# Embedding lookups, pairwise feature dot products and a three-layer perceptron

A Trainium2 kernel in raw Bass, and a series of changes to it. Each change is traced through the code, then its result is given.

For 512 samples in four tiles of 128, GpSimd gathers rows of 14 tables (and one more for tile 3) by indirect DMA, and TensorE transposes them through the two banks of `ring`, from which ScalarE copies them into `emb`. The other 12 tables are looked up by matmul: ScalarE writes the distance of each id from the partition number into `far`, ScalarE and VectorE turn it into one-hot chunks in four `onehot` slots, and TensorE multiplies them with the `hi` and `lo` parts of the table in `acc`. The `gram` matmuls then form all feature products of a tile, VectorE transposes and picks the pairs, and three layers follow. ScalarE, VectorE and TensorE each walk the same list `ORDER`, and counting semaphores such as `oh_used`, `emb_turned` and `gram_done` order their accesses.

## The inputs

The reference program's inputs, by name, type and shape:

~~~text
r_bottom_output: float32 [512, 128]
ids: int32 [512, 26]
tbl_0: float32 [125000, 128]
tbl_1: float32 [1000, 128]
tbl_2: float32 [1000, 128]
tbl_3: float32 [12500, 128]
tbl_4: float32 [1000, 128]
tbl_5: float32 [12500, 128]
tbl_6: float32 [12500, 128]
tbl_7: float32 [12500, 128]
tbl_8: float32 [1250, 128]
tbl_9: float32 [12500, 128]
tbl_10: float32 [12500, 128]
tbl_11: float32 [12500, 128]
tbl_12: float32 [1250, 128]
tbl_13: float32 [1250, 128]
tbl_14: float32 [12500, 128]
tbl_15: float32 [1250, 128]
tbl_16: float32 [1000, 128]
tbl_17: float32 [1000, 128]
tbl_18: float32 [1000, 128]
tbl_19: float32 [1250, 128]
tbl_20: float32 [1000, 128]
tbl_21: float32 [1000, 128]
tbl_22: float32 [1250, 128]
tbl_23: float32 [1250, 128]
tbl_24: float32 [1000, 128]
tbl_25: float32 [1000, 128]
W_top1: float32 [479, 512]
b_top1: float32 [512]
W_top2: float32 [512, 256]
b_top2: float32 [256]
W_top3: float32 [256, 1]
~~~

## The kernel

This version passes the check below.

~~~python
from contextlib import ExitStack
import concourse.bass as bass
from concourse import mybir
F32 = mybir.dt.float32
F32R = mybir.dt.float32r
I32 = mybir.dt.int32
I16 = mybir.dt.int16
ALU = mybir.AluOpType
ACT = mybir.ActivationFunctionType
B = 512
D = 128
TABLES = 26
NF = TABLES + 1
LANES = 128
TILES = B // LANES
Q = 4
QP = 32
FP = 28
U = LANES // Q
LOOKED_UP = [1, 2, 4, 8, 16, 17, 18, 12, 20, 21, 24, 25]
LONG = [8, 12]
NL = len(LOOKED_UP)
GATHERED = [i for i in range(TABLES) if i not in LOOKED_UP]
NG = len(GATHERED)
SLOTS = [i + 1 for i in GATHERED + LOOKED_UP] + [0]
GROUP = 4
GROUPS = [range(a, min(a + GROUP, NG)) for a in range(0, NG, GROUP)]
TURNS = len(GROUPS)
FIRST_TILES = 3
KP = 128
KCS = (8, 10)
MAX_KC = max(KCS)
MAX_HALF = MAX_KC // 2
DELTAS = NF // 2
ZG = 9
ZC = NF // ZG
ZK = ZG * DELTAS
H1, H2 = 512, 256
M1, M2 = H1 // 128, H2 // 128
UNIT = 16
UNITS = U // UNIT
BANKS = 2
GPS = 2
TOP = 4
LOOK = 4
WARM_UP = 3
WARM_ON = 2
OH_RING = 4
PARTS = 2
PART = B // PARTS
HL_RING = 2
LAST = TILES - 1
RAW_RING = 4
FIRST = 4
FAR_RING = 3
SECOND = (4, 6, 8)
def turns_of(t):
    return TURNS + (t >= FIRST_TILES)
def group(t, g):
    return range(NG, NG + 1) if g == TURNS else GROUPS[g]
def looked_up(j):
    return FIRST_TILES * LANES if j == 0 else B
def slot_of(j):
    return NG + j
def chunks(j):
    return KCS[1] if LOOKED_UP[j] in LONG else KCS[0]
def work_order():
    order = []
    behind = {2: (0, 0), 3: (0, 1), 5: (0, 2), 6: (0, 3), 7: (1, 0), 8: (1, 1)}
    order += [("compare", 0, 0)]
    for j in range(NL - 2):
        order += [("compare", j + 1, 0), ("look", j, 0)]
        if j in behind:
            order.append(("turn", *behind[j]))
    order.append(("compare", NL - 1, 0))
    order += [("part", NL - 2, 0), ("turn", 1, 2), ("part", NL - 2, 1), ("part", NL - 1, 0), ("turn", 1, 3),
              ("part", NL - 1, 1), ("bottom", 0, 0), ("bottom", 0, 1), ("gram", 0, (0, 12)), ("turn", 2, 0),
              ("part", NL - 2, 2), ("part", NL - 2, 3), ("gram", 0, (12, 32)), ("turn", 2, 1), ("part", NL - 1, 2),
              ("part", NL - 1, 3), ("gram", 1, (0, 12)), ("pairs", 0, 0), ("bottom", 1, 0), ("turn", 2, 2), ("l1", 0, 0),
              ("l1", 0, 1), ("gram", 1, (12, 32)), ("bottom", 1, 1), ("l1", 0, 2), ("l1", 0, 3), ("turn", 2, 3),
              ("l2", 0, 0), ("pairs", 1, 0), ("gram", 2, (0, 12)), ("turn", 3, 0), ("l1", 1, 0), ("bottom", 2, 0),
              ("gram", 2, (12, 16)), ("turn", 3, 1), ("l1", 1, 1), ("l1", 1, 2), ("gram", 2, (16, 32)), ("l1", 1, 3),
              ("l2", 1, 0), ("turn", 3, 2), ("bottom", 2, 1), ("turn", 3, 3), ("pairs", 2, 0), ("turn", 3, 4), ("gram", 3, (0, 20)),
              ("l1", 2, 0), ("l1", 2, 1), ("l1", 2, 2), ("gram", 3, (20, 32)), ("l1", 2, 3), ("l2", 2, 0),
              ("pairs", 3, 0), ("bottom", 3, 0), ("bottom", 3, 1), ("l1", 3, 0), ("l1", 3, 1), ("l1", 3, 2),
              ("l1", 3, 3), ("l2", 3, 0), ("l2", 3, 1), ("columns", 0, 0), ("l3", 3, 0)]
    return order
ORDER = work_order()
USES = [s for s in ORDER if s[0] in ("turn", "pairs", "l2", "columns", "l3")]
def bank(step, i, part=0):
    return USES.index((step, i, part)) % BANKS
def top_bank(n):
    return GPS + (n + 2) % TOP
def look_bank(j):
    return (j - NL + 2) % LOOK
def spread_bank(j):
    return LOOK + j if j < 2 else look_bank(j)
def part_bank(j, samples):
    return look_bank(j) + 2 * samples
def paired(j):
    return j % 2 == 1
def by_act(j):
    return 2 if j in SECOND else 1
def act_made(j):
    return sum(by_act(i) for i in range(j))
def turn_count(t, g):
    return TURNS * t + g + 1
def tower(nc, bottom, ids, ids_t, ids_16, tables, looked, w1, b1, w2, b2, b2_row, w3, w3_row, out):
    ctx = ExitStack()
    with ctx:
        def sb(name, shape, dt=F32):
            return ctx.enter_context(nc.sbuf_tensor(name, shape, dt))
        def sem(name):
            return ctx.enter_context(nc.semaphore(name))
        with (nc.sbuf_tensor("ids_b", [128, NL - FIRST, B], I16) as ids_b, nc.sbuf_tensor("far", [KP, FAR_RING, B], F32) as far,
              nc.sbuf_tensor("away", [KP, B], F32) as away, nc.sbuf_tensor("idt_h", [NL, B], I16) as idt_h,
              nc.sbuf_tensor("idt_i", [NL, B], I32) as idt_i, nc.sbuf_tensor("idt", [128, B], F32R) as idt,
              nc.sbuf_tensor("pick", [128, FIRST], F32R) as pick):
            pass
        pairs = sb("pairs", [128, 2, NF - 1 + DELTAS, QP])
        zt = sb("zt", [ZK, 2, ZC, LANES])
        h1 = sb("h1", [128, 2, M1, LANES])
        h2 = sb("h2", [128, M2, LANES])
        biased = sb("biased", [128, H2])
        weighted = sb("weighted", [128, H2])
        z = sb("z", [128, NF * DELTAS])
        y = sb("y", [128, LAST])
        y_rows = sb("y_rows", [LAST, LANES])
        y_last = sb("y_last", [1, LANES])
        ids_sb = sb("ids_sb", [128, TILES * TABLES], I32)
        bot = sb("bot", [128, B])
        rows = sb("rows", [128, TILES, NG + 1, D])
        emb = sb("emb", [128, TILES, LANES, FP])
        raw = sb("raw", [KP, RAW_RING, MAX_KC * D])
        hi = sb("hi", [KP, HL_RING, MAX_KC * D], F32R)
        lo = sb("lo", [KP, HL_RING, MAX_KC * D], F32R)
        onehot = sb("onehot", [KP, OH_RING, MAX_HALF, B], F32R)
        row_i = sb("row_i", [KP, 1], I32)
        scrap = sb("scrap", [KP, 1])
        neg_row = sb("neg_row", [KP, 1])
        neg_second = sb("neg_second", [KP, 1])
        ident = sb("ident", [128, 128])
        w1z = sb("w1z", [ZK, ZC, H1])
        w1b = sb("w1b", [128, H1])
        w2_sb = sb("w2_sb", [128, M1, H2])
        w3_sb = sb("w3_sb", [128, M2])
        b1_sb = sb("b1_sb", [128, M1])
        b2_sb = sb("b2_sb", [128, M2])
        w3_rows = sb("w3_rows", [128, H2])
        b2_rows = sb("b2_rows", [128, H2])
        ring = ctx.enter_context(nc.psum_tensor("ring", [128, BANKS, 512], F32))
        acc = ctx.enter_context(nc.psum_tensor("acc", [128, GPS + TOP, 512], F32))
        ids_in = sem("ids_in")
        bot_in = sem("bot_in")
        w1z_in = sem("w1z_in")
        w2_in = sem("w2_in")
        w1b_in = sem("w1b_in")
        first_raw_in = sem("first_raw_in")
        raw_in = [sem(f"raw_in{k}") for k in range(RAW_RING)]
        rows_in = [[sem(f"rows_in{t}_{g}") for g in range(turns_of(t))] for t in range(TILES)]
        out_done = sem("out_done")
        ident_set = sem("ident_set")
        ones_set = sem("ones_set")
        row_set = sem("row_set")
        row_ready = sem("row_ready")
        second_set = sem("second_set")
        hi_ready = sem("hi_ready")
        lo_ready = sem("lo_ready")
        idb_in = [sem(f"idb_in{k}") for k in range((NL - FIRST) // 2)]
        idt_in = sem("idt_in")
        idt_zero = sem("idt_zero")
        idt_ready = sem("idt_ready")
        idt_stored = sem("idt_stored")
        pick_ready = sem("pick_ready")
        first_ready = sem("first_ready")
        ids_spread = sem("ids_spread")
        far_ready = sem("far_ready")
        away_ready = sem("away_ready")
        oh_dve = sem("oh_dve")
        oh_first = sem("oh_first")
        oh_act = sem("oh_act")
        oh_late = sem("oh_late")
        oh_used = sem("oh_used")
        part_done = sem("part_done")
        emb_part = sem("emb_part")
        turned = sem("turned")
        emb_look = sem("emb_look")
        emb_bot = sem("emb_bot")
        emb_turned = sem("emb_turned")
        gram_done = sem("gram_done")
        pairs_ready = sem("pairs_ready")
        z_ready = sem("z_ready")
        pairs_done = sem("pairs_done")
        zt_ready = sem("zt_ready")
        l1_done = sem("l1_done")
        h1_ready = sem("h1_ready")
        l2_done = sem("l2_done")
        h2_act = sem("h2_act")
        h2_dve = sem("h2_dve")
        h2_biased = sem("h2_biased")
        y_ready = sem("y_ready")
        y_turned = sem("y_turned")
        y_copied = sem("y_copied")
        l3_done = sem("l3_done")
        y_last_ready = sem("y_last_ready")
        block = ctx.enter_context(nc.Block())
        @block.sync
        def _(sp):
            def load_rows(j, c0, c1, landed):
                table = looked[j]
                sp.dma_start(raw[:, j % RAW_RING, c0 * D:c1 * D], table[:, c0 * D:c1 * D]).then_inc(landed, 16)
            def load_ids(k):
                sp.dma_start(ids_b[:, 2 * k:2 * k + 2, :].rearrange("p j b -> p (j b)"),
                             ids_16[FIRST + 2 * k:FIRST + 2 * k + 2, :].rearrange("j b -> (j b)").unsqueeze(0)
                             .broadcast_to([128, 2 * B])).then_inc(idb_in[k], 16)
            sp.dma_start(idt_i[:], ids_t).then_inc(idt_in, 16)
            load_rows(0, 0, chunks(0) // 2, first_raw_in)
            load_rows(0, chunks(0) // 2, chunks(0), raw_in[0])
            load_rows(1, 0, chunks(1), raw_in[1])
            sp.wait_ge(first_raw_in, 16)
            load_rows(2, 0, chunks(2), raw_in[2])
            sp.wait_ge(raw_in[0], 16)
            load_rows(3, 0, chunks(3), raw_in[3])
            sp.wait_ge(idt_stored, 16)
            load_ids(0)
            for j in range(RAW_RING, NL):
                sp.wait_ge(lo_ready, 2 * (j - RAW_RING + 1))
                load_rows(j, 0, chunks(j), raw_in[j % RAW_RING])
                if j % 2 and (j - 3) // 2 < len(idb_in):
                    load_ids((j - 3) // 2)
                if j == NL // 2 - 2:
                    sp.dma_start(bot[:], bottom).then_inc(bot_in, 16)
            sp.wait_ge(oh_used, 2 * (NL - 4))
            sp.dma_start(w1b[:], w1[ZC * ZK:, :]).then_inc(w1b_in, 16)
            sp.dma_start(b1_sb[:], b1).then_inc(w1z_in, 16)
            sp.dma_start(b2_sb[:], b2).then_inc(w2_in, 16)
            sp.dma_start(w3_sb[:], w3).then_inc(w2_in, 16)
            sp.dma_start(b2_rows[:], b2_row.broadcast_to([128, H2])).then_inc(w2_in, 16)
            sp.dma_start(w3_rows[:], w3_row.broadcast_to([128, H2])).then_inc(w2_in, 16)
            sp.dma_start(w1z[:, 0, :], w1[0:ZK, :]).then_inc(w1z_in, 16)
            sp.wait_ge(oh_used, 2 * (NL - 3))
            for c in range(1, ZC):
                sp.dma_start(w1z[:, c, :], w1[c * ZK:(c + 1) * ZK, :]).then_inc(w1z_in, 16)
            sp.wait_ge(oh_used, 2 * (NL - 3) + 1)
            sp.dma_start(w2_sb[:], w2.rearrange("(c k) n -> k c n", c=M1)).then_inc(w2_in, 16)
            sp.wait_ge(y_copied, 1)
            sp.dma_start(out[0:LAST * LANES, :].rearrange("(t p) o -> t (p o)", p=LANES), y_rows[:]).then_inc(out_done, 16)
            sp.wait_ge(y_last_ready, 1)
            sp.dma_start(out[LAST * LANES:, :].rearrange("b o -> o b"), y_last[:]).then_inc(out_done, 16)
            sp.wait_ge(out_done, 16 * 2)
        @block.gpsimd
        def _(pool):
            nc.gpsimd.iota(row_i[:], pattern=[[1, 1]], base=0, channel_multiplier=1).then_inc(row_set, 1)
            pool.wait_ge(ones_set, 1)
            nc.gpsimd.affine_select(out=ident[:], in_=ident[:], compare_op=ALU.is_equal, fill=0.0, base=0,
                                    pattern=[[-1, 128]], channel_multiplier=1).then_inc(ident_set, 1)
            pool.wait_ge(ids_in, 16)
            for t in range(TILES):
                for g in range(turns_of(t)):
                    for slot in group(t, g):
                        table = (GATHERED + LOOKED_UP)[slot]
                        col = t * TABLES + table
                        nc.gpsimd.indirect_dma_start(
                            out=rows[:, t, slot, :], out_offset=None, in_=tables[table],
                            in_offset=bass.IndirectOffsetOnAxis(ap=ids_sb[:, col:col + 1], axis=0),
                        ).then_inc(rows_in[t][g], 16)
        @block.scalar
        def _(act):
            def split(j, half=0):
                if j >= HL_RING:
                    act.wait_ge(oh_used, 2 * (j - HL_RING + 1))
                if j == 0:
                    each = chunks(0) // 2 * D
                    act.wait_ge(raw_in[0] if half else first_raw_in, 16)
                    part = slice(half * each, (half + 1) * each)
                    nc.scalar.copy(hi[:, 0, part], raw[:, 0, part]).then_inc(hi_ready, 1)
                    return
                act.wait_ge(raw_in[j % RAW_RING], 16 * (j // RAW_RING + 1))
                nc.scalar.copy(hi[:, j % HL_RING, 0:chunks(j) * D], raw[:, j % RAW_RING, 0:chunks(j) * D]
                               ).then_inc(hi_ready, 2)
            def difference(j):
                if j < FIRST:
                    act.wait_ge(ids_spread, j + 1)
                    of = acc[0:KP, spread_bank(j), 0:looked_up(j)]
                else:
                    act.wait_ge(idb_in[(j - FIRST) // 2], 16)
                    of = ids_b[0:KP, j - FIRST, :]
                if j >= FAR_RING:
                    act.wait_ge(oh_dve, 2 * (j - FAR_RING + 1))
                nc.scalar.activation(far[:, j % FAR_RING, 0:looked_up(j)], of, ACT.Abs,
                                     bias=neg_row[:]).then_inc(far_ready, 1)
            act.dma_start(ids_sb[:], ids).then_inc(ids_in, 16)
            act.wait_ge(row_ready, 1)
            act.wait_ge(second_set, 1)
            nc.scalar.activation(scrap[:], neg_row[:], ACT.Abs)
            for step, t, part in ORDER:
                if step == "compare":
                    if t == 0:
                        difference(0)
                        act.wait_ge(idt_ready, 1)
                        act.dma_start(ids_16, idt_h[:]).then_inc(idt_stored, 16)
                        split(0, 0)
                    n = 2 * t
                    act.wait_ge(far_ready, t + 1)
                    if n >= OH_RING:
                        act.wait_ge(oh_used, n - OH_RING + 1)
                    nc.scalar.activation(onehot[:, n % OH_RING, 0, 0:looked_up(t)], far[:, t % FAR_RING, 0:looked_up(t)],
                                         ACT.Relu, bias=1.0, scale=-1.0).then_inc(oh_act, 1)
                    if t == 0:
                        split(0, 1)
                        difference(1)
                    if 0 < t < HL_RING:
                        split(t)
                    if by_act(t) > 1:
                        if SECOND.index(t):
                            act.wait_ge(oh_act, act_made(t))
                        nc.scalar.activation(away[:], far[:, t % FAR_RING, :], ACT.Abs,
                                             bias=neg_second[:]).then_inc(away_ready, 1)
                        act.wait_ge(away_ready, SECOND.index(t) + 1)
                        nc.scalar.activation(onehot[:, n % OH_RING, 1, :], away[:], ACT.Relu,
                                             bias=1.0, scale=-1.0).then_inc(oh_act, 1)
                    if 0 < t < NL - 1:
                        difference(t + 1)
                elif step == "look":
                    if t + HL_RING < NL:
                        split(t + HL_RING)
                    if paired(t):
                        first, b = slot_of(t - 1), look_bank(t - 1)
                        act.wait_ge(oh_used, 2 * (t + 1))
                        tiles = FIRST_TILES if t == 1 else TILES
                        nc.scalar.copy(emb[:, 0:tiles, :, first:first + 2],
                                       acc[:, b:b + 2, 0:tiles * LANES].rearrange("d j (t p) -> d t p j", t=tiles)
                                       ).then_inc(emb_look, 1 if t == 1 else 2)
                        if t == 1:
                            nc.scalar.copy(emb[:, tiles:, :, first + 1],
                                           acc[:, b + 1, tiles * LANES:].rearrange("d (t p) -> d t p", p=LANES)
                                           ).then_inc(emb_look, 1)
                    if t == NL // 2:
                        act.wait_ge(bot_in, 16)
                        nc.scalar.copy(emb[:, :, :, NF - 1].rearrange("d t (u q) -> d t q u", q=Q),
                                       bot[:].rearrange("d (t q u) -> d t q u", t=TILES, q=Q)).then_inc(emb_bot, 1)
                elif step == "part":
                    samples, half = divmod(part, 2)
                    if (t, part) == (NL - 2, 1):
                        act.wait_ge(part_done, 1)
                        nc.scalar.copy(emb[:, 0:TILES // PARTS, :, slot_of(t)],
                                       acc[:, part_bank(t, 0), 0:PART].rearrange("d (t p) -> d t p", p=LANES)
                                       ).then_inc(emb_part, 1)
                    if (t, half) == (NL - 1, 1):
                        if samples == 0:
                            act.wait_ge(part_done, 2)
                            for i in range(TILES // PARTS):
                                nc.scalar.copy(emb[:, i, :, slot_of(t)],
                                               acc[:, part_bank(t, 0), i * LANES:(i + 1) * LANES]).then_inc(emb_part, 1)
                            continue
                        first, b = slot_of(NL - 2), part_bank(NL - 2, samples)
                        act.wait_ge(part_done, samples + 2)
                        nc.scalar.copy(emb[:, samples * TILES // PARTS:(samples + 1) * TILES // PARTS, :, first:first + 2],
                                       acc[:, b:b + 2, 0:PART].rearrange("d j (t p) -> d t p j", p=LANES)
                                       ).then_inc(emb_part, 1)
                elif step == "turn":
                    act.wait_ge(turned, turn_count(t, part))
                    b = bank(step, t, part)
                    slots = group(t, part)
                    n = len(slots)
                    nc.scalar.copy(emb[:, t, :, slots[0]:slots[0] + n],
                                   ring[:, b, 0:n * LANES].rearrange("d (p f) -> d p f", f=n)
                                   ).then_inc(emb_turned, 1)
                elif step == "pairs":
                    if t >= 2:
                        act.wait_ge(l1_done, 2 * (t - 1))
                    act.wait_ge(pairs_done, t + 1)
                    b = bank(step, t)
                    nc.scalar.copy(zt[:, t % 2, :, :], ring[0:ZK, b, 0:ZC * LANES].rearrange("k (c p) -> k c p", c=ZC)
                                   ).then_inc(zt_ready, 1)
                elif step == "l1":
                    if t == 0:
                        act.wait_ge(w1z_in, 16 * (ZC + 1))
                    if t >= 2:
                        act.wait_ge(l2_done, t - 1)
                    half, m = divmod(part, M1 // 2)
                    if m == 0:
                        continue
                    act.wait_ge(l1_done, 2 * t + half + 1)
                    for n in range(M1 // 2):
                        m = M1 // 2 * half + n
                        nc.scalar.activation(h1[:, t % 2, m, :], acc[:, top_bank(2 * t + half), n * LANES:(n + 1) * LANES],
                                             ACT.Relu, bias=b1_sb[:, m:m + 1]).then_inc(h1_ready, 1)
                elif step == "l2" and (t, part) == (LAST, 0):
                    b = bank(step, t, part)
                    act.wait_ge(w2_in, 16 * 5)
                    act.wait_ge(l2_done, LAST + 1)
                    nc.scalar.activation(h2[:, 0, :], ring[:, b, 0:LANES], ACT.Relu,
                                         bias=b2_sb[:, 0:1]).then_inc(h2_act, 1)
                elif step == "columns":
                    act.wait_ge(y_turned, 1)
                    nc.scalar.copy(y_rows[:], ring[0:LAST, bank(step, t), 0:LANES]).then_inc(y_copied, 1)
                elif step == "l3":
                    act.wait_ge(l3_done, 1)
                    nc.scalar.copy(y_last[:], ring[0:1, bank(step, t), 0:LANES]).then_inc(y_last_ready, 1)
        @block.vector
        def _(dve):
            nc.vector.memset(ident[:], 1.0).then_inc(ones_set, 1)
            nc.vector.memset(idt[:].bitcast(F32), 0.0).then_inc(idt_zero, 1)
            nc.vector.memset(neg_second[:], -float(KP)).then_inc(second_set, 1)
            dve.wait_ge(row_set, 1)
            nc.vector.tensor_scalar(neg_row[:], row_i[:], -1.0, None, ALU.mult).then_inc(row_ready, 1)
            dve.wait_ge(ident_set, 1)
            nc.vector.tensor_copy(pick[:], ident[:, 0:FIRST]).then_inc(pick_ready, 1)
            dve.wait_ge(idt_in, 16)
            dve.wait_ge(idt_zero, 1)
            nc.vector.tensor_copy(idt[0:NL, :], idt_i[:]).then_inc(first_ready, 1)
            nc.vector.tensor_copy(idt_h[:], idt_i[:]).then_inc(idt_ready, 1)
            def rest(t, half):
                start, end = half * chunks(t) // 2 * D, (half + 1) * chunks(t) // 2 * D
                dve.wait_ge(hi_ready, 2 * t + half + 1)
                if t >= HL_RING:
                    dve.wait_ge(oh_used, 2 * (t - HL_RING + 1))
                nc.vector.tensor_tensor(lo[:, t % HL_RING, start:end], raw[:, t % RAW_RING, start:end],
                                        hi[:, t % HL_RING, start:end].bitcast(F32),
                                        ALU.subtract).then_inc(lo_ready, 1)
            for step, t, part in ORDER:
                if step == "compare":
                    dve.wait_ge(far_ready, t + 1)
                    for half in range(2):
                        n = 2 * t + half
                        if n >= OH_RING:
                            dve.wait_ge(oh_used, n - OH_RING + 1)
                        for k in range(by_act(t) if half == 0 else 0, chunks(t) // 2):
                            c = half * chunks(t) // 2 + k
                            of = slice(0, looked_up(t) if t < NL - 2 else PART)
                            ins = nc.vector.tensor_scalar(onehot[:, n % OH_RING, k, of], far[:, t % FAR_RING, of], float(KP * c),
                                                          None, ALU.is_equal)
                            if n == 0 and k < chunks(t) // 2 - 1:
                                ins.then_inc(oh_first, 1)
                        ins.then_inc(oh_dve, 1)
                        rest(t, half)
                    if t == NL - 1:
                        for n in range(2 * (NL - 2), 2 * NL):
                            j, half = divmod(n, 2)
                            for k in range(by_act(j) if half == 0 else 0, chunks(j) // 2):
                                c = half * chunks(j) // 2 + k
                                ins = nc.vector.tensor_scalar(onehot[:, n % OH_RING, k, PART:], far[:, j % FAR_RING, PART:],
                                                              float(KP * c), None, ALU.is_equal)
                            ins.then_inc(oh_late, 1)
                elif step == "gram":
                    if part[1] != U:
                        continue
                    if t >= 2:
                        dve.wait_ge(z_ready, t - 1)
                    dve.wait_ge(gram_done, UNITS * (t + 1))
                    grams = acc[:, 0:UNITS, 0:UNIT * NF].rearrange("p n (u g) -> p g n u", g=NF)
                    nc.vector.transpose(pairs[:, t % 2, 0:NF - 1, :].rearrange("p g (n u) -> p g n u", n=UNITS),
                                        grams[:, 1:NF]).then_inc(pairs_ready, 1)
                    nc.vector.transpose(pairs[:, t % 2, NF - 1:, :].rearrange("p g (n u) -> p g n u", n=UNITS),
                                        grams[:, 0:DELTAS]).then_inc(pairs_ready, 1)
                    dve.wait_ge(pairs_ready, 2 * (t + 1))
                    if t:
                        dve.wait_ge(pairs_done, t)
                    start = pairs[:, t % 2, 0, 0:1]
                    picked = bass.AP(start.tensor, start.offset, [list(start.ap[0]), [QP + 1, NF], [QP, DELTAS]])
                    nc.vector.tensor_copy(z[:].rearrange("p (g e) -> p g e", g=NF), picked).then_inc(z_ready, 1)
                elif step == "l2" and t < LAST:
                    if t == 0:
                        dve.wait_ge(w2_in, 16 * 5)
                    if t:
                        dve.wait_ge(y_ready, t)
                    dve.wait_ge(l2_done, t + 1)
                    nc.vector.tensor_tensor(biased[:], ring[:, bank(step, t), 0:H2], b2_rows[:],
                                            ALU.add).then_inc(h2_biased, 1)
                    dve.wait_ge(h2_biased, t + 1)
                    nc.vector.scalar_tensor_tensor(weighted[:], biased[:], 0.0, w3_rows[:], ALU.max, ALU.mult,
                                                   accum_out=y[:, t:t + 1]).then_inc(y_ready, 1)
                elif step == "l2" and part == 1:
                    dve.wait_ge(l2_done, LAST + 2)
                    nc.vector.tensor_scalar(h2[:, 1, :], ring[:, bank(step, t, 1), 0:LANES],
                                            b2_sb[:, 1:2], 0.0, ALU.add, ALU.max).then_inc(h2_dve, 1)
        @block.tensor
        def _(pe):
            def wait_emptied(step, t, part=0):
                n = USES.index((step, t, part))
                if n < BANKS:
                    return
                was, i, g = USES[n - BANKS]
                if was == "turn":
                    pe.wait_ge(emb_turned, turn_count(i, g))
                elif was == "pairs":
                    pe.wait_ge(zt_ready, i + 1)
                elif was == "l2" and i < LAST:
                    pe.wait_ge(h2_biased, i + 1)
                elif was == "l2":
                    pe.wait_ge(h2_dve if g else h2_act, 1)
                elif was == "columns":
                    pe.wait_ge(y_copied, 1)
            def warm(count):
                for n in range(count):
                    nc.tensor.matmul(acc[:, look_bank(0), 0:LANES], ident[:], ident[:], start=True, stop=True)
            pe.wait_ge(ident_set, 1)
            warm(WARM_UP)
            for step, t, part in ORDER:
                b = bank(step, t, part) if step in ("turn", "pairs", "l2", "columns", "l3") else None
                if step == "compare":
                    if t > 0:
                        continue
                    pe.wait_ge(pick_ready, 1)
                    pe.wait_ge(first_ready, 1)
                    for n in range(FIRST):
                        nc.tensor.matmul(acc[:, spread_bank(n), 0:looked_up(n)], pick[:, n:n + 1].broadcast_to([128, 128]),
                                         idt[:, 0:looked_up(n)], start=True, stop=True).then_inc(ids_spread, 1)
                    warm(WARM_ON)
                elif step == "look":
                    if t >= LOOK:
                        pe.wait_ge(emb_look, (t - LOOK) // 2 * 2 + 2)
                    for half in range(2):
                        n = 2 * t + half
                        if n > 0:
                            pe.wait_ge(oh_dve, n + 1)
                        pe.wait_ge(hi_ready, n + 1)
                        for part_of in (hi, lo):
                            if part_of is lo:
                                pe.wait_ge(lo_ready, n + 1)
                            each = chunks(t) // 2
                            for i in range(each):
                                k = (i + by_act(t)) % each if half == 0 else i
                                if n == 0 and part_of is hi and k >= by_act(t):
                                    if k < each - 1:
                                        pe.wait_ge(oh_first, k - by_act(t) + 1)
                                    else:
                                        pe.wait_ge(oh_dve, 1)
                                c = each * half + k
                                if part_of is hi and c < by_act(t):
                                    pe.wait_ge(oh_act, act_made(t) + c + 1)
                                mm = nc.tensor.matmul(acc[:, look_bank(t), 0:looked_up(t)], part_of[:, t % HL_RING, c * D:(c + 1) * D],
                                                      onehot[:, n % OH_RING, k, 0:looked_up(t)],
                                                      start=(half == 0 and i == 0 and part_of is hi),
                                                      stop=(half == 1 and i == each - 1 and part_of is lo))
                        mm.then_inc(oh_used, 1)
                elif step == "part":
                    samples, half = divmod(part, 2)
                    b = part_bank(t, samples)
                    if half == 0:
                        pe.wait_ge(emb_look, NL - 4 + 2 * samples)
                    n = 2 * t + half
                    if samples == 0:
                        pe.wait_ge(oh_dve, n + 1)
                        pe.wait_ge(hi_ready, n + 1)
                    else:
                        pe.wait_ge(oh_late, n - 2 * (NL - 2) + 1)
                    each = chunks(t) // 2
                    for part_of in (hi, lo):
                        if samples == 0 and part_of is lo:
                            pe.wait_ge(lo_ready, n + 1)
                        for i in range(each):
                            k = (i + by_act(t)) % each if half == 0 else i
                            c = each * half + k
                            if samples == 0 and part_of is hi and c < by_act(t):
                                pe.wait_ge(oh_act, act_made(t) + c + 1)
                            mm = nc.tensor.matmul(acc[:, b, 0:PART], part_of[:, t % HL_RING, c * D:(c + 1) * D],
                                                  onehot[:, n % OH_RING, k, samples * PART:(samples + 1) * PART],
                                                  start=(half == 0 and i == 0 and part_of is hi),
                                                  stop=(half == 1 and i == each - 1 and part_of is lo))
                    if (t, half) == (NL - 1, 1) or (t, part) == (NL - 2, 1):
                        mm.then_inc(part_done, 1)
                elif step == "turn":
                    wait_emptied(step, t, part)
                    slots = group(t, part)
                    pe.wait_ge(rows_in[t][part], 16 * len(slots))
                    turn = ring[:, b, 0:len(slots) * LANES].rearrange("d (p f) -> d p f", f=len(slots))
                    for n, slot in enumerate(slots):
                        mm = nc.tensor.transpose(turn[:, :, n], rows[:, t, slot, :],
                                                 ident[:])
                    mm.then_inc(turned, 1)
                elif step == "gram":
                    start, end = part
                    if start == 0:
                        if t == 0:
                            pe.wait_ge(emb_bot, 1)
                        else:
                            pe.wait_ge(pairs_ready, 2 * t)
                        pe.wait_ge(emb_part, t + 2 if t < TILES // PARTS else 4)
                        pe.wait_ge(emb_turned, turn_count(t, turns_of(t) - 1))
                    for k in range(start, end):
                        unit, at = divmod(k, UNIT)
                        if t == 0 and k == UNIT:
                            pe.wait_ge(emb_part, 3)
                        for q in range(Q):
                            one = emb[:, t, Q * k + q, 0:NF]
                            mm = nc.tensor.matmul(acc[QP * q:QP * q + NF, unit, at * NF:(at + 1) * NF],
                                                  one, one, start=True, stop=True)
                        if at == UNIT - 1:
                            mm.then_inc(gram_done, 1)
                elif step == "pairs":
                    wait_emptied(step, t)
                    pe.wait_ge(z_ready, t + 1)
                    for c in range(ZC):
                        mm = nc.tensor.transpose(ring[0:ZK, b, c * LANES:(c + 1) * LANES],
                                                 z[:, c * ZK:(c + 1) * ZK], ident[:])
                    mm.then_inc(pairs_done, 1)
                elif step == "bottom":
                    n = 2 * t + part
                    if n == 0:
                        pe.wait_ge(w1b_in, 16)
                    if n == 2:
                        pe.wait_ge(emb_part, 4)
                    if n >= TOP:
                        pe.wait_ge(h1_ready, M1 // 2 * (n - TOP + 1))
                    for m in range(M1 // 2):
                        c = M1 // 2 * part + m
                        nc.tensor.matmul(acc[:, top_bank(n), m * LANES:(m + 1) * LANES], w1b[:, c * 128:(c + 1) * 128],
                                         bot[:, t * LANES:(t + 1) * LANES], start=(m == 0), stop=False)
                elif step == "l1":
                    half, m = divmod(part, M1 // 2)
                    if part == 0:
                        pe.wait_ge(zt_ready, t + 1)
                    if t == 0 and part == 0:
                        pe.wait_ge(w1z_in, 16 * (ZC + 1))
                    for c in range(ZC):
                        mm = nc.tensor.matmul(acc[:, top_bank(2 * t + half), m * LANES:(m + 1) * LANES],
                                              w1z[:, c, part * 128:(part + 1) * 128], zt[:, t % 2, c, :],
                                              start=False, stop=(m == M1 // 2 - 1 and c == ZC - 1))
                    if part % 2:
                        mm.then_inc(l1_done, 1)
                elif step == "l2" and t < LAST:
                    wait_emptied(step, t)
                    if t == 0:
                        pe.wait_ge(w2_in, 16 * 5)
                    for k in range(M1):
                        pe.wait_ge(h1_ready, M1 * t + k + 1)
                        mm = nc.tensor.matmul(ring[:, b, 0:H2], h1[:, t % 2, k, :], w2_sb[:, k, :], start=(k == 0),
                                              stop=(k == M1 - 1))
                    mm.then_inc(l2_done, 1)
                elif step == "l2":
                    if part == 0:
                        wait_emptied(step, t, 0)
                        wait_emptied(step, t, 1)
                        turns = [(0, 0), (1, 0), (0, 1), (1, 1), (2, 0), (3, 0)]
                    else:
                        turns = [(2, 1), (3, 1)]
                    for k, m in turns:
                        if m == 0:
                            pe.wait_ge(h1_ready, M1 * t + k + 1)
                        mm = nc.tensor.matmul(ring[:, bank(step, t, m), 0:LANES], w2_sb[:, k, m * 128:(m + 1) * 128],
                                              h1[:, t % 2, k, :], start=(k == 0), stop=(k == M1 - 1))
                    mm.then_inc(l2_done, 1)
                elif step == "columns":
                    wait_emptied(step, t)
                    pe.wait_ge(y_ready, LAST)
                    nc.tensor.transpose(ring[0:LAST, b, 0:LANES], y[:], ident[:]).then_inc(y_turned, 1)
                elif step == "l3":
                    wait_emptied(step, t)
                    for k in range(M2):
                        pe.wait_ge(h2_dve if k else h2_act, 1)
                        mm = nc.tensor.matmul(ring[0:1, b, 0:LANES], w3_sb[:, k:k + 1], h2[:, k, :],
                                              start=(k == 0), stop=(k == M2 - 1))
                    mm.then_inc(l3_done, 1)
def pair_rows():
    rows = []
    for g in range(NF):
        for delta in range(1, DELTAS + 1):
            i, j = sorted((SLOTS[g], SLOTS[(g + delta) % NF]))
            rows.append(i * (2 * NF - i - 1) // 2 + j - i - 1)
    return rows
def kernel(**inputs):
    import numpy as np
    import concourse.bacc as bacc
    from concourse.bass_utils import run_bass_kernel_spmd
    nc = bacc.Bacc("TRN2", target_bir_lowering=False, num_devices=1)
    arrays = {}
    def given(name, array):
        array = np.ascontiguousarray(array)
        arrays[name] = array
        return nc.dram_tensor(name, array.shape, mybir.dt.from_np(array.dtype), kind="ExternalInput").ap()
    w1 = np.asarray(inputs["W_top1"])
    order = pair_rows() + list(range(NF * DELTAS, w1.shape[0]))
    ids = np.asarray(inputs["ids"]).reshape(TILES, Q, U, TABLES).transpose(0, 2, 1, 3).reshape(TILES, LANES, TABLES)
    bottom_d = given("bottom_t", np.asarray(inputs["r_bottom_output"]).T)
    ids_d = given("ids", ids.transpose(1, 0, 2).reshape(LANES, TILES * TABLES))
    ids_t_d = given("ids_t", ids.reshape(B, TABLES).T[LOOKED_UP])
    ids_16_d = nc.dram_tensor("ids_16", (NL, B), I16, kind="Internal").ap()
    tables_d = {i: given(f"tbl_{i}", inputs[f"tbl_{i}"]) for i in GATHERED + LOOKED_UP[:1]}
    looked_d = []
    for j, i in enumerate(LOOKED_UP):
        table = np.asarray(inputs[f"tbl_{i}"])
        table = table[np.minimum(np.arange(KP * chunks(j)), table.shape[0] - 1)]
        looked_d.append(given(f"looked_{i}", table.reshape(chunks(j), KP, D).transpose(1, 0, 2).reshape(KP, -1)))
    w1_d = given("w1", w1[order])
    b1_d = given("b1", np.asarray(inputs["b_top1"]).reshape(M1, 128).T)
    w2_d = given("w2", inputs["W_top2"])
    b2_d = given("b2", np.asarray(inputs["b_top2"]).reshape(M2, 128).T)
    b2_row_d = given("b2_row", np.asarray(inputs["b_top2"]).reshape(1, H2))
    w3_row_d = given("w3_row", np.asarray(inputs["W_top3"]).reshape(1, H2))
    w3_d = given("w3", np.asarray(inputs["W_top3"]).reshape(M2, 128).T)
    out_d = nc.dram_tensor("out", (B, 1), F32, kind="ExternalOutput").ap()
    tower(nc, bottom_d, ids_d, ids_t_d, ids_16_d, tables_d, looked_d, w1_d, b1_d, w2_d, b2_d, b2_row_d, w3_d, w3_row_d, out_d)
    return run_bass_kernel_spmd(nc, [arrays], core_ids=[0]).results[0]["out"]
~~~

## The check

Each version is built for the chip and then run in the instruction-level simulator with its race detector on. The run must end, and the outputs must be finite and agree with the reference within bounds. A version can fail by a data race (a PSUM bank conflict among them), a semaphore race, a deadlock, NaN or inf, wrong values, a read of memory that it has not written, or a refusal by the build. The simulator fills memory that was never written with NaN and refuses most reads of bytes that still belong to an earlier tile.

## Change 1, to the kernel above

~~~diff
--- before.py
+++ after.py
@@ -54,10 +54,9 @@
 FIRST = 4
 FAR_RING = 3
 SECOND = (4, 6, 8)
-def turns_of(t):
-    return TURNS + (t >= FIRST_TILES)
 def group(t, g):
-    return range(NG, NG + 1) if g == TURNS else GROUPS[g]
+    slots = GROUPS[g]
+    return range(slots[0], NG + 1) if g == TURNS - 1 and t >= FIRST_TILES else slots
 def looked_up(j):
     return FIRST_TILES * LANES if j == 0 else B
 def slot_of(j):
@@ -80,7 +79,7 @@
               ("l1", 0, 1), ("gram", 1, (12, 32)), ("bottom", 1, 1), ("l1", 0, 2), ("l1", 0, 3), ("turn", 2, 3),
               ("l2", 0, 0), ("pairs", 1, 0), ("gram", 2, (0, 12)), ("turn", 3, 0), ("l1", 1, 0), ("bottom", 2, 0),
               ("gram", 2, (12, 16)), ("turn", 3, 1), ("l1", 1, 1), ("l1", 1, 2), ("gram", 2, (16, 32)), ("l1", 1, 3),
-              ("l2", 1, 0), ("turn", 3, 2), ("bottom", 2, 1), ("turn", 3, 3), ("pairs", 2, 0), ("turn", 3, 4), ("gram", 3, (0, 20)),
+              ("l2", 1, 0), ("turn", 3, 2), ("bottom", 2, 1), ("turn", 3, 3), ("pairs", 2, 0), ("gram", 3, (0, 20)),
               ("l1", 2, 0), ("l1", 2, 1), ("l1", 2, 2), ("gram", 3, (20, 32)), ("l1", 2, 3), ("l2", 2, 0),
               ("pairs", 3, 0), ("bottom", 3, 0), ("bottom", 3, 1), ("l1", 3, 0), ("l1", 3, 1), ("l1", 3, 2),
               ("l1", 3, 3), ("l2", 3, 0), ("l2", 3, 1), ("columns", 0, 0), ("l3", 3, 0)]
@@ -157,7 +156,7 @@
         w1b_in = sem("w1b_in")
         first_raw_in = sem("first_raw_in")
         raw_in = [sem(f"raw_in{k}") for k in range(RAW_RING)]
-        rows_in = [[sem(f"rows_in{t}_{g}") for g in range(turns_of(t))] for t in range(TILES)]
+        rows_in = [[sem(f"rows_in{t}_{g}") for g in range(TURNS)] for t in range(TILES)]
         out_done = sem("out_done")
         ident_set = sem("ident_set")
         ones_set = sem("ones_set")
@@ -256,7 +255,7 @@
                                     pattern=[[-1, 128]], channel_multiplier=1).then_inc(ident_set, 1)
             pool.wait_ge(ids_in, 16)
             for t in range(TILES):
-                for g in range(turns_of(t)):
+                for g in range(TURNS):
                     for slot in group(t, g):
                         table = (GATHERED + LOOKED_UP)[slot]
                         col = t * TABLES + table
@@ -521,15 +520,15 @@
                                 pe.wait_ge(lo_ready, n + 1)
                             each = chunks(t) // 2
                             for i in range(each):
-                                k = (i + by_act(t)) % each if half == 0 else i
-                                if n == 0 and part_of is hi and k >= by_act(t):
-                                    if k < each - 1:
-                                        pe.wait_ge(oh_first, k - by_act(t) + 1)
+                                if n == 0 and part_of is hi:
+                                    if i < each - 1:
+                                        pe.wait_ge(oh_first, i + 1)
                                     else:
                                         pe.wait_ge(oh_dve, 1)
+                                k = (i + 1) % each if half == 0 and by_act(t) else i
                                 c = each * half + k
-                                if part_of is hi and c < by_act(t):
-                                    pe.wait_ge(oh_act, act_made(t) + c + 1)
+                                if part_of is hi and c == 0 and by_act(t):
+                                    pe.wait_ge(oh_act, act_made(t))
                                 mm = nc.tensor.matmul(acc[:, look_bank(t), 0:looked_up(t)], part_of[:, t % HL_RING, c * D:(c + 1) * D],
                                                       onehot[:, n % OH_RING, k, 0:looked_up(t)],
                                                       start=(half == 0 and i == 0 and part_of is hi),
@@ -551,10 +550,10 @@
                         if samples == 0 and part_of is lo:
                             pe.wait_ge(lo_ready, n + 1)
                         for i in range(each):
-                            k = (i + by_act(t)) % each if half == 0 else i
+                            k = (i + 1) % each if half == 0 and by_act(t) else i
                             c = each * half + k
-                            if samples == 0 and part_of is hi and c < by_act(t):
-                                pe.wait_ge(oh_act, act_made(t) + c + 1)
+                            if samples == 0 and part_of is hi and c == 0 and by_act(t):
+                                pe.wait_ge(oh_act, act_made(t))
                             mm = nc.tensor.matmul(acc[:, b, 0:PART], part_of[:, t % HL_RING, c * D:(c + 1) * D],
                                                   onehot[:, n % OH_RING, k, samples * PART:(samples + 1) * PART],
                                                   start=(half == 0 and i == 0 and part_of is hi),
@@ -571,15 +570,11 @@
                                                  ident[:])
                     mm.then_inc(turned, 1)
                 elif step == "gram":
-                    start, end = part
-                    if start == 0:
-                        if t == 0:
-                            pe.wait_ge(emb_bot, 1)
-                        else:
-                            pe.wait_ge(pairs_ready, 2 * t)
-                        pe.wait_ge(emb_part, t + 2 if t < TILES // PARTS else 4)
-                        pe.wait_ge(emb_turned, turn_count(t, turns_of(t) - 1))
-                    for k in range(start, end):
+                    if t == 0:
+                        pe.wait_ge(emb_bot, 1)
+                    pe.wait_ge(emb_part, t + 2 if t < TILES // PARTS else 4)
+                    pe.wait_ge(emb_turned, turn_count(t, TURNS - 1))
+                    for k in range(U):
                         unit, at = divmod(k, UNIT)
                         if t == 0 and k == UNIT:
                             pe.wait_ge(emb_part, 3)
~~~

The change folds tile 3's extra turn into its last group, and rewrites the one-hot waits and chunk order in `look` and `part` and the `gram` loop and waits on TensorE. Two things are to be checked: whether every `onehot` chunk made by ScalarE is covered by an `oh_act` wait before its matmul, and whether `gram_done` and `acc[:, 0:UNITS]` stay in step with VectorE's reads.

`act_made(t)` sums `by_act(i)` for `i` below `t`, so `pe.wait_ge(oh_act, act_made(t))` stops short of table `t`'s own chunk; for table 0 it waits for 0. Chunk 1 of tables 4, 6 and 8 has no `oh_act` wait of its own. Each `gram` step now runs all 32 `k` and adds 2 to `gram_done`, so tile 0's two steps add 4 where VectorE waits for 2. Both places are broken, but TensorE has to pass `("look", 0, 0)` first.

There `each` is 4 and the new line waits for `oh_first` at `i + 1`: 1, 2, then 3 at `i` = 2. VectorE's first half of table 0 runs `k` = 1, 2, 3. Only `k < chunks(t) // 2 - 1` increments `oh_first`, so it ends at 2, and `k` = 3 increments `oh_dve`.

The unguarded chunk 0 comes only at `i` = 3, behind this wait. TensorE stops with `oh_used` at 0. ScalarE's `split(2)` needs 2 of it, VectorE's `n` = 4 needs 1, and SP needs `lo_ready` at 6 with 4 given. Nothing left adds to `oh_first`: a deadlock.

Verdict: it deadlocks.

Result: the version deadlocked.

~~~text
DeadlockException: Deadlock detected!
simulate(): machine quiescent with 10 timeline(s) still parked — deadlock:
  Core 0: PE is stuck at I-778 (Matmult, kernel.py:532): oh_first (Sem148) is 2 and must be >= 3. Everything found on this core that adds to it has run; DVE I-519 (TensorScalarPtr, kernel.py:431) is the last in program order.
  Core 0: PL is stuck at I-2525 (EventSemaphore, just after kernel.py:262): barrier_Pool_Activation_PE_DVE_SP_gather (Sem96) is 0 and must be >= 4. ACT I-2516 (Drain, just after kernel.py:399) would add 1, but comes 128 instructions after I-302, where ACT is stuck; 3 more instructions would add to it.
[cut]
~~~

## Change 2, to the kernel above

~~~diff
--- before.py
+++ after.py
@@ -54,10 +54,9 @@
 FIRST = 4
 FAR_RING = 3
 SECOND = (4, 6, 8)
-def turns_of(t):
-    return TURNS + (t >= FIRST_TILES)
 def group(t, g):
-    return range(NG, NG + 1) if g == TURNS else GROUPS[g]
+    slots = GROUPS[g]
+    return range(slots[0], NG + 1) if g == TURNS - 1 and t >= FIRST_TILES else slots
 def looked_up(j):
     return FIRST_TILES * LANES if j == 0 else B
 def slot_of(j):
@@ -80,7 +79,7 @@
               ("l1", 0, 1), ("gram", 1, (12, 32)), ("bottom", 1, 1), ("l1", 0, 2), ("l1", 0, 3), ("turn", 2, 3),
               ("l2", 0, 0), ("pairs", 1, 0), ("gram", 2, (0, 12)), ("turn", 3, 0), ("l1", 1, 0), ("bottom", 2, 0),
               ("gram", 2, (12, 16)), ("turn", 3, 1), ("l1", 1, 1), ("l1", 1, 2), ("gram", 2, (16, 32)), ("l1", 1, 3),
-              ("l2", 1, 0), ("turn", 3, 2), ("bottom", 2, 1), ("turn", 3, 3), ("pairs", 2, 0), ("turn", 3, 4), ("gram", 3, (0, 20)),
+              ("l2", 1, 0), ("turn", 3, 2), ("bottom", 2, 1), ("turn", 3, 3), ("pairs", 2, 0), ("gram", 3, (0, 20)),
               ("l1", 2, 0), ("l1", 2, 1), ("l1", 2, 2), ("gram", 3, (20, 32)), ("l1", 2, 3), ("l2", 2, 0),
               ("pairs", 3, 0), ("bottom", 3, 0), ("bottom", 3, 1), ("l1", 3, 0), ("l1", 3, 1), ("l1", 3, 2),
               ("l1", 3, 3), ("l2", 3, 0), ("l2", 3, 1), ("columns", 0, 0), ("l3", 3, 0)]
@@ -157,7 +156,7 @@
         w1b_in = sem("w1b_in")
         first_raw_in = sem("first_raw_in")
         raw_in = [sem(f"raw_in{k}") for k in range(RAW_RING)]
-        rows_in = [[sem(f"rows_in{t}_{g}") for g in range(turns_of(t))] for t in range(TILES)]
+        rows_in = [[sem(f"rows_in{t}_{g}") for g in range(TURNS)] for t in range(TILES)]
         out_done = sem("out_done")
         ident_set = sem("ident_set")
         ones_set = sem("ones_set")
@@ -256,7 +255,7 @@
                                     pattern=[[-1, 128]], channel_multiplier=1).then_inc(ident_set, 1)
             pool.wait_ge(ids_in, 16)
             for t in range(TILES):
-                for g in range(turns_of(t)):
+                for g in range(TURNS):
                     for slot in group(t, g):
                         table = (GATHERED + LOOKED_UP)[slot]
                         col = t * TABLES + table
@@ -289,6 +288,13 @@
                     act.wait_ge(oh_dve, 2 * (j - FAR_RING + 1))
                 nc.scalar.activation(far[:, j % FAR_RING, 0:looked_up(j)], of, ACT.Abs,
                                      bias=neg_row[:]).then_inc(far_ready, 1)
+            def first_chunk(j):
+                n = 2 * j
+                act.wait_ge(far_ready, j + 1)
+                if n >= OH_RING:
+                    act.wait_ge(oh_used, n - OH_RING + 1)
+                nc.scalar.activation(onehot[:, n % OH_RING, 0, 0:looked_up(j)], far[:, j % FAR_RING, 0:looked_up(j)],
+                                     ACT.Relu, bias=1.0, scale=-1.0).then_inc(oh_act, 1)
             act.dma_start(ids_sb[:], ids).then_inc(ids_in, 16)
             act.wait_ge(row_ready, 1)
             act.wait_ge(second_set, 1)
@@ -301,11 +307,8 @@
                         act.dma_start(ids_16, idt_h[:]).then_inc(idt_stored, 16)
                         split(0, 0)
                     n = 2 * t
-                    act.wait_ge(far_ready, t + 1)
-                    if n >= OH_RING:
-                        act.wait_ge(oh_used, n - OH_RING + 1)
-                    nc.scalar.activation(onehot[:, n % OH_RING, 0, 0:looked_up(t)], far[:, t % FAR_RING, 0:looked_up(t)],
-                                         ACT.Relu, bias=1.0, scale=-1.0).then_inc(oh_act, 1)
+                    if t < NL - 1:
+                        first_chunk(t)
                     if t == 0:
                         split(0, 1)
                         difference(1)
@@ -321,6 +324,8 @@
                                              bias=1.0, scale=-1.0).then_inc(oh_act, 1)
                     if 0 < t < NL - 1:
                         difference(t + 1)
+                    if t == NL - 2:
+                        first_chunk(NL - 1)
                 elif step == "look":
                     if t + HL_RING < NL:
                         split(t + HL_RING)
@@ -578,7 +583,7 @@
                         else:
                             pe.wait_ge(pairs_ready, 2 * t)
                         pe.wait_ge(emb_part, t + 2 if t < TILES // PARTS else 4)
-                        pe.wait_ge(emb_turned, turn_count(t, turns_of(t) - 1))
+                        pe.wait_ge(emb_turned, turn_count(t, TURNS - 1))
                     for k in range(start, end):
                         unit, at = divmod(k, UNIT)
                         if t == 0 and k == UNIT:
~~~

The change folds tile 3's extra turn into its last group and moves ScalarE's first one-hot chunk of the last table to the end of the preceding `compare` step. Two things are to be checked: whether the `oh_used` wait in `first_chunk(NL - 1)` can be met by work not queued behind it, and whether each `ring` bank reuse in `USES` still waits for its previous content.

`first_chunk(NL - 1)` has `n` = 22 and waits for `far_ready` at 12, which `difference(11)` gives just before, and for `oh_used` at 19. That count is the first half of `("look", 9, 0)`, the step after `("compare", 10, 0)`. TensorE needs `emb_look` at 6 there (the copies of look 1, 3 and 5), `hi_ready` at 19 (`split(9)`, called in look 7) and `oh_act` at 13 (table 9's chunk), all earlier in ScalarE's program. `oh_dve` and `lo_ready` at 19 come from VectorE's compare 9, whose own `oh_used` waits end at 16 and whose other waits ScalarE meets earlier. Nothing is queued behind the wait. Count 19 also ends the reads of `n` = 18, the previous user of slot 2, and table 11 still makes `oh_act` 15, equal to `act_made(11)` + 1.

In `USES`, entries 20 to 26 are `pairs` 2, `l2` 2, `pairs` 3, both `l2` 3, `columns` and `l3`. Looking two entries back, they wait for `emb_turned` 15 and 16, `zt_ready` 3, `h2_biased` 3, `zt_ready` 4, `h2_act` and `h2_dve`: each is the read that emptied that bank.

Verdict: it passes the check.

Result: the version passed the check.

## Change 3, to the kernel above

~~~diff
--- before.py
+++ after.py
@@ -54,10 +54,9 @@
 FIRST = 4
 FAR_RING = 3
 SECOND = (4, 6, 8)
-def turns_of(t):
-    return TURNS + (t >= FIRST_TILES)
 def group(t, g):
-    return range(NG, NG + 1) if g == TURNS else GROUPS[g]
+    slots = GROUPS[g]
+    return range(slots[0], NG + 1) if g == TURNS - 1 and t >= FIRST_TILES else slots
 def looked_up(j):
     return FIRST_TILES * LANES if j == 0 else B
 def slot_of(j):
@@ -80,7 +79,7 @@
               ("l1", 0, 1), ("gram", 1, (12, 32)), ("bottom", 1, 1), ("l1", 0, 2), ("l1", 0, 3), ("turn", 2, 3),
               ("l2", 0, 0), ("pairs", 1, 0), ("gram", 2, (0, 12)), ("turn", 3, 0), ("l1", 1, 0), ("bottom", 2, 0),
               ("gram", 2, (12, 16)), ("turn", 3, 1), ("l1", 1, 1), ("l1", 1, 2), ("gram", 2, (16, 32)), ("l1", 1, 3),
-              ("l2", 1, 0), ("turn", 3, 2), ("bottom", 2, 1), ("turn", 3, 3), ("pairs", 2, 0), ("turn", 3, 4), ("gram", 3, (0, 20)),
+              ("l2", 1, 0), ("turn", 3, 2), ("bottom", 2, 1), ("turn", 3, 3), ("pairs", 2, 0), ("gram", 3, (0, 20)),
               ("l1", 2, 0), ("l1", 2, 1), ("l1", 2, 2), ("gram", 3, (20, 32)), ("l1", 2, 3), ("l2", 2, 0),
               ("pairs", 3, 0), ("bottom", 3, 0), ("bottom", 3, 1), ("l1", 3, 0), ("l1", 3, 1), ("l1", 3, 2),
               ("l1", 3, 3), ("l2", 3, 0), ("l2", 3, 1), ("columns", 0, 0), ("l3", 3, 0)]
@@ -157,7 +156,7 @@
         w1b_in = sem("w1b_in")
         first_raw_in = sem("first_raw_in")
         raw_in = [sem(f"raw_in{k}") for k in range(RAW_RING)]
-        rows_in = [[sem(f"rows_in{t}_{g}") for g in range(turns_of(t))] for t in range(TILES)]
+        rows_in = [[sem(f"rows_in{t}_{g}") for g in range(TURNS)] for t in range(TILES)]
         out_done = sem("out_done")
         ident_set = sem("ident_set")
         ones_set = sem("ones_set")
@@ -256,7 +255,7 @@
                                     pattern=[[-1, 128]], channel_multiplier=1).then_inc(ident_set, 1)
             pool.wait_ge(ids_in, 16)
             for t in range(TILES):
-                for g in range(turns_of(t)):
+                for g in range(TURNS):
                     for slot in group(t, g):
                         table = (GATHERED + LOOKED_UP)[slot]
                         col = t * TABLES + table
@@ -578,7 +577,7 @@
                         else:
                             pe.wait_ge(pairs_ready, 2 * t)
                         pe.wait_ge(emb_part, t + 2 if t < TILES // PARTS else 4)
-                        pe.wait_ge(emb_turned, turn_count(t, turns_of(t) - 1))
+                        pe.wait_ge(emb_turned, turn_count(t, TURNS - 1))
                     for k in range(start, end):
                         unit, at = divmod(k, UNIT)
                         if t == 0 and k == UNIT:
~~~

The change removes tile 3's separate fifth turn and gathers and transposes its slot `NG` with the last group, dropping `turns_of`. Two things are to be checked: whether the bank order from the shortened `USES` still makes `wait_emptied` cover each `ring` reuse, and whether the `rows_in`, `turned` and `emb_turned` counts cover slot `NG` of tile 3 before `gram` reads `emb`.

Taking out `("turn", 3, 4)` removes entry 21 of `USES`; entries 0 to 20 keep their banks, and the later ones change parity for all engines, since each calls `bank`. `wait_emptied` looks two entries back. `l2` 2 at 21 follows `("turn", 3, 3)` and waits for `emb_turned` 16. `pairs` 3 waits for `zt_ready` 3, `l2` 3 for `h2_biased` 3 and `zt_ready` 4, `columns` for `h2_act`, and `l3` for `h2_dve`. Each of these reads precedes the waiting step in `ORDER`, so every reuse is covered and can proceed.

For tile 3, `group(3, 3)` is slots 12, 13 and 14. Three gathers add 48 to `rows_in[3][3]`, and TensorE waits for `16 * len(slots)`, also 48. The transposes fill 384 of the bank's 512 columns. One `turned` increment sits on the last of them; the Trainium skill, "TensorE: Matmul & The Clock Gate", says matmuls complete in program order, so it covers all three.

ScalarE waits for `turned` 16 and copies three slots into `emb[:, 3, :, 12:15]`, making `emb_turned` 16. `gram` waits for `turn_count(3, 3)`, which is 12 + 3 + 1 = 16.

Verdict: it passes the check.

Result: the version passed the check.

## Change 4, on top of change 3

~~~diff
--- before.py
+++ after.py
@@ -425,10 +425,10 @@
                         n = 2 * t + half
                         if n >= OH_RING:
                             dve.wait_ge(oh_used, n - OH_RING + 1)
-                        for k in range(by_act(t) if half == 0 else 0, chunks(t) // 2):
+                        for k in range(1 if by_act(t) and half == 0 else 0, chunks(t) // 2):
                             c = half * chunks(t) // 2 + k
                             of = slice(0, looked_up(t) if t < NL - 2 else PART)
-                            ins = nc.vector.tensor_scalar(onehot[:, n % OH_RING, k, of], far[:, t % FAR_RING, of], float(KP * c),
+                            ins = nc.vector.tensor_scalar(onehot[:, n % OH_RING, k, of], far[:, t % FAR_RING, of], float(c),
                                                           None, ALU.is_equal)
                             if n == 0 and k < chunks(t) // 2 - 1:
                                 ins.then_inc(oh_first, 1)
@@ -437,14 +437,12 @@
                     if t == NL - 1:
                         for n in range(2 * (NL - 2), 2 * NL):
                             j, half = divmod(n, 2)
-                            for k in range(by_act(j) if half == 0 else 0, chunks(j) // 2):
+                            for k in range(chunks(j) // 2):
                                 c = half * chunks(j) // 2 + k
                                 ins = nc.vector.tensor_scalar(onehot[:, n % OH_RING, k, PART:], far[:, j % FAR_RING, PART:],
-                                                              float(KP * c), None, ALU.is_equal)
+                                                              float(c), None, ALU.is_equal)
                             ins.then_inc(oh_late, 1)
                 elif step == "gram":
-                    if part[1] != U:
-                        continue
                     if t >= 2:
                         dve.wait_ge(z_ready, t - 1)
                     dve.wait_ge(gram_done, UNITS * (t + 1))
~~~

The change alters VectorE's one-hot comparison constant and chunk ranges, and lets VectorE act on every `gram` step instead of only a tile's last. Two things are to be checked: whether `float(c)` is the value `far` holds for an id in chunk `c`, and whether the `gram` branch's transposes, waits and `z_ready` increments occur once per tile.

`far` holds the absolute value of id minus partition, since `neg_row` is the negated partition number. An id in chunk `c` therefore gives 128 times `c` on its partition, and `float(c)` selects other ids from chunk 1 on. `ORDER` has nine `gram` steps for four tiles, so VectorE's branch adds 9 to `z_ready`, not 4. Both places are wrong, yet a wrong value shows only in the outputs, and every `gram` step stands behind all compare steps.

The third place is the chunk range. `by_act(t)` is 1 or 2, never false, so VectorE's first half starts at 1 for every table. For table 4, `n` is 8 and the slot is 0: VectorE writes chunk 1 there, and ScalarE writes `onehot[:, n % OH_RING, 1, :]`, the same bytes.

VectorE waits for `far_ready` 5 and `oh_used` 5. ScalarE waits for the same two and its own `away_ready`. ScalarE's closest tie to VectorE is `oh_used` 6 in `split(4)`, which through `lo_ready` 6 reaches only compare 2. The two writes are unordered, a data race. The late loop overlaps ScalarE's chunk 0 of tables 10 and 11 too, but follows compare 11.

Verdict: it fails with a data race.

Result: the version failed with a data race.

~~~text
RaceCondition: Single-core race (core 0)
WRITE(onehot) without proper synchronization with prior op WRITE(onehot) which is DVE instruction #46, but this WRITE is only synchronized with DVE instructions through #34.
Prior Instruction I-577 : DVE TensorScalarPtr wait:S[oh_used]>=5 out=[dt.float32r@onehot_set+512:[[10240, 128], [1, 512]]] in=[dt.float32@far_set+512:[[1536, 128], [1, 512]], 1] op0=AluOpType.is_equal reverse0=False op1=AluOpType.bypass reverse1=False apply_transpose=False is_tensor_scalar_addr=False is_scalar_tensor_tensor=False is_tensor_tensor_scan=False negate_second_output=False 
Current Instruction I-332 : ACT Activation wait:S[away_ready]>=1 out=[dt.float32r@onehot_set+512:[[10240, 128], [1, 512]]] in=[dt.float32@away_set:[[512, 128], [1, 512]], 1, -1, 0] func=ActivationFunctionType.Relu  update:S[oh_act]++1
~~~

## Change 5, on top of change 2

~~~diff
--- before.py
+++ after.py
@@ -54,9 +54,10 @@
 FIRST = 4
 FAR_RING = 3
 SECOND = (4, 6, 8)
+def turns_of(t):
+    return TURNS + (t >= FIRST_TILES)
 def group(t, g):
-    slots = GROUPS[g]
-    return range(slots[0], NG + 1) if g == TURNS - 1 and t >= FIRST_TILES else slots
+    return range(NG, NG + 1) if g == TURNS else GROUPS[g]
 def looked_up(j):
     return FIRST_TILES * LANES if j == 0 else B
 def slot_of(j):
@@ -79,7 +80,7 @@
               ("l1", 0, 1), ("gram", 1, (12, 32)), ("bottom", 1, 1), ("l1", 0, 2), ("l1", 0, 3), ("turn", 2, 3),
               ("l2", 0, 0), ("pairs", 1, 0), ("gram", 2, (0, 12)), ("turn", 3, 0), ("l1", 1, 0), ("bottom", 2, 0),
               ("gram", 2, (12, 16)), ("turn", 3, 1), ("l1", 1, 1), ("l1", 1, 2), ("gram", 2, (16, 32)), ("l1", 1, 3),
-              ("l2", 1, 0), ("turn", 3, 2), ("bottom", 2, 1), ("turn", 3, 3), ("pairs", 2, 0), ("gram", 3, (0, 20)),
+              ("l2", 1, 0), ("turn", 3, 2), ("bottom", 2, 1), ("turn", 3, 3), ("turn", 3, 4), ("pairs", 2, 0), ("gram", 3, (0, 20)),
               ("l1", 2, 0), ("l1", 2, 1), ("l1", 2, 2), ("gram", 3, (20, 32)), ("l1", 2, 3), ("l2", 2, 0),
               ("pairs", 3, 0), ("bottom", 3, 0), ("bottom", 3, 1), ("l1", 3, 0), ("l1", 3, 1), ("l1", 3, 2),
               ("l1", 3, 3), ("l2", 3, 0), ("l2", 3, 1), ("columns", 0, 0), ("l3", 3, 0)]
@@ -156,7 +157,7 @@
         w1b_in = sem("w1b_in")
         first_raw_in = sem("first_raw_in")
         raw_in = [sem(f"raw_in{k}") for k in range(RAW_RING)]
-        rows_in = [[sem(f"rows_in{t}_{g}") for g in range(TURNS)] for t in range(TILES)]
+        rows_in = [[sem(f"rows_in{t}_{g}") for g in range(turns_of(t))] for t in range(TILES)]
         out_done = sem("out_done")
         ident_set = sem("ident_set")
         ones_set = sem("ones_set")
@@ -255,7 +256,7 @@
                                     pattern=[[-1, 128]], channel_multiplier=1).then_inc(ident_set, 1)
             pool.wait_ge(ids_in, 16)
             for t in range(TILES):
-                for g in range(TURNS):
+                for g in range(turns_of(t)):
                     for slot in group(t, g):
                         table = (GATHERED + LOOKED_UP)[slot]
                         col = t * TABLES + table
@@ -583,7 +584,7 @@
                         else:
                             pe.wait_ge(pairs_ready, 2 * t)
                         pe.wait_ge(emb_part, t + 2 if t < TILES // PARTS else 4)
-                        pe.wait_ge(emb_turned, turn_count(t, TURNS - 1))
+                        pe.wait_ge(emb_turned, turn_count(t, turns_of(t) - 1))
                     for k in range(start, end):
                         unit, at = divmod(k, UNIT)
                         if t == 0 and k == UNIT:
~~~

The change splits tile 3's slot `NG` back into its own fifth turn, placed between turn `(3, 3)` and `("pairs", 2, 0)`, and restores `turns_of`. Two things are to be checked: whether each `ring` bank in the new `USES` order is emptied by a copy that ScalarE can reach before TensorE reuses it, and whether tile 3's `gram` waits for `emb_turned` to count the fifth turn.

In the new `USES`, `("turn", 3, 2)`, `("turn", 3, 3)` and `("turn", 3, 4)` are entries 18 to 20 and `pairs` 2 is 21. The fifth turn waits for `emb_turned` 15, `pairs` 2 for 16, and `l2` 2 at entry 22 for `turn_count(3, 4)`, which is 17. ScalarE walks the three turns in the same order ahead of `pairs` 2, and each copy waits only for `turned` 15, 16 or 17, which TensorE gives in the turn itself. No copy sits behind a step that needs its bank. After that, `pairs` 3 waits for `zt_ready` 3, the two `l2` 3 entries for `h2_biased` 3 and `zt_ready` 4, `columns` for `h2_act`, and `l3` for `h2_dve`.

`turns_of(3)` is 5, so `rows_in[3]` has five semaphores. `group(3, 4)` is slot 14 alone: one gather adds 16, and TensorE waits for 16.

ScalarE copies that slot into `emb[:, 3, :, 14:15]` as its seventeenth turn. Tile 3's `gram` waits for `turn_count(t, turns_of(t) - 1)`, which is 17, so it includes the fifth turn; tiles 0 to 2 still wait for 4, 8 and 12.

Verdict: it passes the check.

Result: the version passed the check.
